# A change to a kernel

A Trainium2 kernel in raw Bass. Each change is traced through the code before it is run; then its result is given, and at the end why.

## The inputs

The reference program's inputs, by name, type and shape:

~~~text
x: float32 [1250, 512]
src: int32 [40000]
dst: int32 [40000]
L0_gnn_w_self: float32 [512, 512]
L0_gnn_w_neigh: float32 [512, 512]
L0_gnn_bias: float32 [512]
L0_gnn_gamma: float32 [512]
L0_gnn_beta: float32 [512]
L0_mix_w_qkv: float32 [512, 1536]
L0_mix_proj_mat: float32 [8, 64, 64]
L0_mix_w_proj: float32 [512, 512]
L0_mix_b_proj: float32 [512]
L0_ffn_ln_scale: float32 [512]
L0_ffn_ln_bias: float32 [512]
L0_ffn_shared_in_w: float32 [2048, 512]
L0_ffn_shared_out_w: float32 [512, 1024]
L0_ffn_shared_out_b: float32 [512]
L0_ffn_expert_in_w: float32 [2048, 512]
L0_ffn_expert_out_weight: float32 [8, 512, 1024]
L0_ffn_expert_out_bias: float32 [8, 512]
L0_ffn_group_gate_w: float32 [2, 512]
L0_ffn_expert_gate_w: float32 [8, 512]
L0_ffn_group_bias: float32 [2]
L0_ffn_expert_bias: float32 [8]
~~~

## The kernel

This version passes the check below. Parts that the changes do not touch are left out, as marked.

~~~python
from contextlib import ExitStack
import numpy as np
import concourse.bass as bass
from concourse import mybir
F32 = mybir.dt.float32
F16 = mybir.dt.float16
I32 = mybir.dt.int32
ALU = mybir.AluOpType
ACT = mybir.ActivationFunctionType
AX = mybir.AxisListType
NODES = 1250
EDGES = 40000
DIM = 512
HEADS = 8
HD = DIM // HEADS
HID = 1024
EXP = 8
EPG = 4
P = 125
TILES = NODES // P
C = DIM // 128
J = HID // 128
PAIRS = HEADS // 2
ETILES = EDGES // P
BLK = 125
NBLK = NODES // BLK
SUB = 25
SUBS = BLK // SUB
NSUB = NODES // SUB
CH = 8
KEYS = SUB * TILES
ROUNDS = ETILES // CH
EXTRA = NBLK * (ROUNDS - 1)
ITEMS = EXTRA + 1
FIX = NBLK - 1
G0 = 4
NFIX = FIX * SUBS
EW = ETILES + CH * (ROUNDS + 1)
RING = 4
KRING = 4
ROUND = 1.5 * 2.0 ** 23
EPS = 1e-5
WS = 256.0
HS = 16.0
NSLOT = 8
NSTG = 2
GROUPS = [(0, 4), (4, 4), (8, 2)]
MEANS = [(0, 1, 2), (3, 4, 5), (6, 7), (8, 9)] + [()] * 8
PARTS = [(0, 112), (112, P)]
U_V, U_PROJ, U_SELF, U_NEIGH = 0, 1, 2, 3
U_EIN, U_SIN, U_EXP = 4, 8, 12
U_SOUT = U_EXP + 2 * EXP
UNITS = U_SOUT + 2
TOPK = 2
ST = 128
NT = (TOPK * NODES - EXP) // ST + EXP
NG = NT + 1
ROWW = 2 * HID
def unit_needs(u):
    if u < NSLOT - 2:
        return None
    old = u - NSLOT
    for last, what in ((-1, ("q_mm", 3 * PAIRS)), (U_V, ("kv_mm", TILES)), (U_PROJ, ("pr_mm", TILES)), (U_NEIGH, ("gn_mm", TILES)), (U_EIN + 3, ("eh_mm", 2 * TILES)),
                       (U_SIN + 3, ("h_mm", 3 * J))):
        if old <= last:
            return what
    return "expert", (old - U_EXP) // 2
def build(nc, a, out):
    with ExitStack() as ctx:
        def sb(name, shape, dt=F32):
            return ctx.enter_context(nc.sbuf_tensor(name, shape, dt))
        def sem(name):
            return ctx.enter_context(nc.semaphore(name))
        PS = ctx.enter_context(nc.psum_tensor("banks", [128, 8, 512], F32))
        ps = [PS[:, i, :] for i in range(8)]
# ... lines 76 to 78 left out
        xT = sb("xT", [128, 2, C, NODES], F16)
        nacc, nagg = 2 * NBLK * DIM, 2 * C * NODES
        big = sb("big", [128, nacc + nagg], F16)
        W = sb("W", [128, NSLOT, 2, 2048], F16)
        stg = sb("stg", [128, NSTG, 2048])
        aggacc = big[:, 0:nacc].bitcast(F32).rearrange("p (b d) -> p b d", b=NBLK)
        qphi = big[:, 0:2 * PAIRS * NODES].bitcast(F32).rearrange("p (r n) -> p r n", r=PAIRS)
        scr = big[:, nacc:nacc + nagg].bitcast(F32)
        aggT = big[:, nacc:nacc + nagg].rearrange("p (s c n) -> p s c n", s=2, c=C)
        hT = big[:, 0:2 * J * NODES].rearrange("p (s j n) -> p s j n", s=2, j=J)
        wqk = stg[:, :, :].rearrange("p u n -> p (u n)").rearrange("p (k n) -> p k n", k=8)
        Wqp = W[:, NSLOT - 2:NSLOT, :, :].rearrange("p k s (c n) -> p s k c n", c=C)
        mscr = xnf[:, :, :].rearrange("p t d -> p (t d)")
# ... lines 92 to 100 left out
        def scr_v(t):
            return stv[:, t % 2, :].rearrange("p (r n) -> p r n", r=PAIRS)
        def attn(t):
            return mscr[0:P, 512 * (t % 2):512 * (t % 2) + 512].rearrange("p (z n) -> p z n", z=2)
        def attT(t):
            return mscr[:, 1024 + 1000 * (t % 2):2024 + 1000 * (t % 2)].bitcast(F16)[:, 0:2 * C * P].rearrange(
                "p (s c n) -> p s c n", s=2, c=C)
# ... lines 108 to 112 left out
        kvbd = sb("kvbd", [128, PAIRS, 130])
# ... lines 114 to 127 left out
        L = sb("L", [P, TILES, 10])
# ... lines 129 to 158 left out
        CT = [half16[:, z * NODES:(z + 1) * NODES].rearrange("p (t d) -> p t d", t=TILES) for z in range(2)]
# ... lines 160 to 172 left out
        h_rows = nc.dram_tensor("h_rows", (NODES, ROWW), F16).ap()
        y_rows = nc.dram_tensor("y_rows", ((NT + 2) * ST, DIM), F32).ap()
        tok_of = nc.dram_tensor("tok_of", (NG * ST, 1), I32).ap()
# ... lines 176 to 183 left out
                 "k_mm", "kv_mm", "ring_free", "k_neg", "q_neg", "k_exp", "k_rel", "v_ev", "k_rdy", "kvacc_mm", "kvbd_rdy",
                 "q_mm", "q_exp", "q_rel", "q_rdy",
                 "at_mm", "at_z", "at_rdy", "tT_mm", "tT_h", "tT_rdy", "pr_mm", "pr_add",
                 "gn_mm", "gn_cp",
                 "y_rdy", "yT_mm", "yT_a", "yT_h", "yT_rdy", "gws_rdy", "v_ones", "gate_mm", "gt_req", "gt_exp", "cnt_rdy", "cntT_mm", "cntT_ev",
                 "eh_mm", "eh_silu", "eh_f", "eh_h", "eh_l", "rt_sel", "rt_mm", "tok_zero", "etab_rdy", "slots_rdy", "tok_put", "tok_ld",
                 "g_rdy", "turned", "hg_h", "hg_l", "me_mm", "y_cp", "y_st",
                 "h_mm", "h_silu", "h_f", "h_h", "h_rdy", "so_mm", "so_add", "yg_use", "stored")
        S = {n: sem(n) for n in names}
        hr_st = [sem(f"hr_st{i}") for i in range(2)]
        g_in = [sem(f"g_in{i}") for i in range(2)]
        yg_in = [sem(f"yg_in{i}") for i in range(4)]
        stg_in = [sem(f"stg_in{i}") for i in range(NSTG)]
        block = ctx.enter_context(nc.Block())
        kvb = [ps[3], ps[5]]
        qb = [ps[0], ps[1], ps[2], ps[4]]
        turned = [PS[:, 2 * z:2 * z + 2, :].rearrange("p b (j n) -> p (b j) n", n=ST) for z in range(2)]
        sobank = [ps[i] for i in (5, 6, 7, 0, 1, 2, 3, 4)]
        def late_units(e):
            return range(U_EXP + 2 * e + 6, min(U_EXP + 2 * e + 8, UNITS))
        @block.sync
        def _(sp):
            sp.dma_start(scr[0:80, 3940:4440].bitcast(I32), a["dst"].rearrange("(p n) -> p n", p=80)).then_inc(S["ld_edges"], 16)
            for p0, p1 in PARTS:
                sp.dma_start(keyT[p0:p1, 0:ETILES].bitcast(I32), a["dstT"][p0:p1, :]).then_inc(S["ld_edges"], 16)
                sp.dma_start(scr[p0:p1, 3300:3300 + ETILES].bitcast(I32), a["srcT"][p0:p1, :]).then_inc(S["ld_edges"], 16)
            xv = a["x"].rearrange("(t p) d -> p t d", p=P)
            for g, (t0, nt) in enumerate(GROUPS):
                for p0, p1 in PARTS:
                    sp.dma_start(x[p0:p1, t0:t0 + nt, :], xv[p0:p1, t0:t0 + nt, :]).then_inc(S[f"ld_x{g}"], 16)
            sp.dma_start(wqk, a["wqkT"]).then_inc(S["ld_wqk"], 16)
            sp.wait_ge(S["pool_bd"], 1)
            for h in range(HEADS):
                r, o = h // 2, HD * (h % 2)
                sp.dma_start(projbd[o:o + HD, r, o:o + HD], a["proj_mat"][h]).then_inc(S["ld_bd"], 16)
            for z in range(2):
                sp.dma_start(ob[9 * z:9 * z + 9, :], a["ob"]).then_inc(S["ld_small"], 16)
# ... lines 221 to 241 left out
        def _(pool):
            n_ch = [0]
            def link(ins):
                n_ch[0] += 1
                ins.then_inc(S["pool_ch"], 1)
                pool.wait_ge(S["pool_ch"], n_ch[0])
# ... lines 248 to 252 left out
            g.iota(scr[0:16, 1088:1089].bitcast(I32), pattern=[[1, 1]], base=0, channel_multiplier=1).then_inc(S["iota_rdy"], 1)
            g.iota(scr[0:NBLK, 1300:1300 + EXTRA].bitcast(I32), pattern=[[1, EXTRA]], base=0, channel_multiplier=0).then_inc(S["iota_rdy"], 1)
            link(g.memset(ident[:, :], 0.0))
            link(g.memset(tri[:, :], 0.0))
# ... lines 257 to 262 left out
            g.memset(projbd[:, :, :], 0.0).then_inc(S["pool_bd"], 1)
            g.memset(kvbd[:, :, :], 0.0).then_inc(S["pool_const"], 1)
            g.memset(ones16[:, :], 1.0).then_inc(S["pool_const"], 1)
            g.iota(kbase[:, :].bitcast(I32), pattern=[[KEYS, NSUB]], base=0, channel_multiplier=0).then_inc(S["iota_rdy"], 1)
# ... lines 267 to 270 left out
            def rows_low(t):
                pool.wait_ge(S["xs_h"], t + 1)
                g.tensor_tensor(xs[:, 1, t, :], xn[:, t, :], xs[:, 0, t, :], ALU.subtract).then_inc(S["xs_l"], 1)
            def wp_low(n):
                k = (n + 4) % 8
                pool.wait_ge(S["wp_h"], n + 1)
                sl = slice((k % 4) * 128, (k % 4) * 128 + 128)
                g.tensor_tensor(Wqp[:, 1, k // 4, :, sl], wps[n].rearrange("p (c n) -> p c n", c=C), Wqp[:, 0, k // 4, :, sl],
                                ALU.subtract).then_inc(S["wp_rdy"], 1)
# ... lines 280 to 312 left out
            def gather(i):
                g.indirect_dma_start(hg[i % 2], None, h_rows, bass.IndirectOffsetOnAxis(ap=tokidx[:, i:i + 1], axis=0)
                                     ).then_inc(g_in[i % 2], 16)
            def gathered(i):
                pool.wait_ge(g_in[i % 2], 16 * (i // 2 + 1))
                pool.nop().then_inc(S["g_rdy"], 1)
# ... lines 319 to 355 left out
        def _(act):
            s = nc.scalar
            def unit(u):
                act.wait_ge(stg_in[u % NSTG], 16 * (u // NSTG + 1))
                what = unit_needs(u)
                if what and what[0] == "expert":
                    act.wait_ge(S["me_mm"], ends[what[1]] + 1)
                elif what:
                    act.wait_ge(S[what[0]], what[1])
                s.activation(W[:, u % NSLOT, 0, :], stg[:, u % NSTG, :], ACT.Copy, scale=WS).then_inc(S["w_h"], 1)
            sq = [0]
            def sqrts(t0, nt):
                sq[0] += 1
                act.wait_ge(S["sq_req"], sq[0])
                s.activation(rs[:, 1, t0:t0 + nt], rs[:, 0, t0:t0 + nt], ACT.Sqrt).then_inc(S["sq_done"], 1)
            act.wait_ge(S["pool_const"], 1)
            s.activation(ident16[:, :], ident[:, :], ACT.Copy).then_inc(S["id_rdy"], 1)
            def rows_high(t):
                act.wait_ge(S["xn_rdy"], t + 1)
                s.activation(xs[:, 0, t, :], xn[:, t, :], ACT.Copy).then_inc(S["xs_h"], 1)
            def xT_out(t):
                act.wait_ge(S["xT_mm"], t + 1)
                s.activation(xT[:, :, :, t * P:(t + 1) * P],
                             PS[:, 2 * (t % 2):2 * (t % 2) + 2, 0:C * P].rearrange("p s (c n) -> p s c n", c=C), ACT.Copy).then_inc(S["xT_rdy"], 1)
            def wp_out(n):
                act.wait_ge(S["wp_mm"], n + 1)
                s.activation(wps[n], ps[6 + n % 2][:, :], ACT.Copy, scale=WS).then_inc(S["wp_a"], 1)
            def wp_high(n):
                k = (n + 4) % 8
                act.wait_ge(S["wp_a"], n + 1)
                s.activation(Wqp[:, 0, k // 4, :, (k % 4) * 128:(k % 4) * 128 + 128],
                             wps[n].rearrange("p (c n) -> p c n", c=C), ACT.Copy).then_inc(S["wp_h"], 1)
            sqrts(*GROUPS[0])
            for t in range(4):
# ... lines 390 to 416 left out
            def counts_out(i, q):
                n = min(2, SUBS - 2 * q)
                s.activation(CT[i % 2][:, :, 2 * SUB * q:2 * SUB * q + SUB * n],
                             ps[q][:, 0:n * KEYS].rearrange("p (d t) -> p t d", t=TILES), ACT.Copy).then_inc(S["ct_rdy"], 1)
            def aggregate_out(i):
                act.wait_ge(S["agg_mm"], i + 1)
                if i == 0:
                    act.wait_ge(S["wp_rdy"], 8)
                s.activation(aggacc[0:BLK, i, :], ps[4][0:BLK, :], ACT.Copy).then_inc(S["agg_ev"], 1)
            def key_phi(t):
                o = 1024 * (t % 2)
                if t == 0:
                    act.wait_ge(S["xs_l"], TILES)
                act.wait_ge(S["k_mm"], t + 1)
                if t >= 2:
                    act.wait_ge(S["k_rdy"], t - 1)
                s.activation(mscr[0:P, o:o + 512], ps[6][0:P, :], ACT.Relu, scale=-1 / WS).then_inc(S["k_neg"], 1)
                s.activation(mscr[0:P, o + 512:o + 1024], ps[6][0:P, :], ACT.Relu, scale=1 / WS).then_inc(S["k_rel"], 1)
                act.wait_ge(S["k_neg"], t + 1)
                s.activation(mscr[0:P, o:o + 512], mscr[0:P, o:o + 512], ACT.Exp, scale=-1.0).then_inc(S["k_exp"], 1)
            def value_out(t):
                act.wait_ge(S["kv_mm"], t + 1)
                if t >= 2:
                    act.wait_ge(S["kvacc_mm"], t - 1)
                s.activation(scr_v(t)[:, :, 0:128], ps[7][0:P, :].rearrange("p (r n) -> p r n", r=PAIRS), ACT.Copy,
                             scale=1 / WS).then_inc(S["v_ev"], 1)
            for g in range(NFIX):
                i, j = g // SUBS, g % SUBS
                if j in (1, 3, 4):
                    act.wait_ge(S["oh_used"], g + 1)
                    if j == 1 and i >= 2:
                        act.wait_ge(S["agg_mm"], i - 1)
                        act.wait_ge(S["deg_a"], i - 1)
                    counts_out(i, j // 2)
                if j == 4 and i:
                    aggregate_out(i - 1)
                if g >= G0 and (g - G0) % 4 == 0 and g < G0 + 4 * TILES:
                    key_phi((g - G0) // 4)
                if g >= G0 and (g - G0) % 4 == 2 and g < G0 + 4 * TILES:
                    value_out((g - G0) // 4)
            aggregate_out(FIX - 1)
            act.wait_ge(S["tab_rdy"], 1)
            items = act.value_load(tab[0:1, 2 * ITEMS:2 * ITEMS + 1], min_val=1, max_val=ITEMS)
            with act.Fori(0, items) as i:
                for q in range(3):
                    n = min(2, SUBS - 2 * q)
                    act.wait_ge(S["x_used"], i * SUBS + min(2 * q + 2, SUBS))
                    s.activation(CT[0][:, :, 2 * SUB * q:2 * SUB * q + SUB * n],
                                 ps[q][:, 0:n * KEYS].rearrange("p (d t) -> p t d", t=TILES), ACT.Copy).then_inc(S["x_ct"], 1)
            def means_T(b):
                act.wait_ge(S["aT_mm"], b + 1)
                s.activation(aggT[:, 0, :, b * BLK:(b + 1) * BLK], ps[6 + b % 2][:, 0:C * BLK].rearrange("p (c n) -> p c n", c=C),
                             ACT.Copy).then_inc(S["aT_h"], 1)
            n = 0
            for t0, nt in GROUPS:
                for r in range(PAIRS):
                    o, w = 1024 * (n % 2), nt * P
                    act.wait_ge(S["q_mm"], n + 1)
                    if n >= 2:
                        act.wait_ge(S["q_rdy"], n - 1)
                    else:
                        act.wait_ge(S["k_rdy"], TILES)
                    s.activation(mscr[:, o:o + w], qb[n % 4][:, 0:w], ACT.Relu, scale=-1 / WS).then_inc(S["q_neg"], 1)
                    s.activation(mscr[:, o + 512:o + 512 + w], qb[n % 4][:, 0:w], ACT.Relu, scale=1 / WS).then_inc(S["q_rel"], 1)
                    act.wait_ge(S["q_neg"], n + 1)
                    s.activation(mscr[:, o:o + w], mscr[:, o:o + w], ACT.Exp, scale=-1.0).then_inc(S["q_exp"], 1)
                    for b in (range(3), range(3, NBLK))[n] if n < 2 else ():
                        means_T(b)
                    if n in (4, 8):
                        unit(n // 4)
                    n += 1
            for t in range(TILES):
                act.wait_ge(S["tT_mm"], t + 1)
                if t >= 2:
                    act.wait_ge(S["pr_mm"], t - 1)
                s.activation(attT(t)[:, 0], ps[6 + t % 2][:, 0:C * P].rearrange("p (c n) -> p c n", c=C), ACT.Copy).then_inc(S["tT_h"], 1)
                if 1 <= t <= 6:
                    unit(2 + t)
            def gnn_out(t):
                act.wait_ge(S["gn_mm"], t + 1)
                s.copy(xn[:, t, :], ps[t % 4][0:P, :]).then_inc(S["gn_cp"], 1)
            def yT_high(n):
                (t0, nt), c = GROUPS[n // C], n % C
                o, w = 512 * (n % 2), nt * P
                act.wait_ge(S["yT_mm"], n + 1)
                if n >= 2:
                    act.wait_ge(S["yT_rdy"], n - 1)
                s.activation(ysc[:, o:o + w], ps[6 + n % 2][:, 0:w], ACT.Identity, scale=lnsb[:, 0, c:c + 1],
                             bias=lnsb[:, 1, c:c + 1]).then_inc(S["yT_a"], 1)
                act.wait_ge(S["yT_a"], n + 1)
                s.activation(xT[:, 0, c, t0 * P:t0 * P + w], ysc[:, o:o + w], ACT.Copy).then_inc(S["yT_h"], 1)
            def hid_e(t, us=(0, 1)):
                for u in us:
                    n = 2 * t + u
                    act.wait_ge(S["eh_mm"], n + 1)
                    if n >= 2:
                        act.wait_ge(S["eh_f"], n - 1)
                    s.activation(mscr[0:P, 512 * u:512 * (u + 1)], ps[2 * u][0:P, :], ACT.Silu, scale=1 / WS).then_inc(S["eh_silu"], 1)
                    act.wait_ge(S["eh_f"], n + 1)
                    if t >= 2 and u == 0:
                        act.wait_ge(hr_st[t % 2], 16 * (t // 2))
                    s.activation(hrow[t % 2][:, 512 * u:512 * (u + 1)], mscr[0:P, 1024 + 512 * u:1536 + 512 * u],
                                 ACT.Copy).then_inc(S["eh_h"], 1)
            act.wait_ge(S["tok_zero"], 2)
            act.dma_start(tok_of.rearrange("(p i) o -> p (i o)", p=128), zero_i[:, :]).then_inc(S["y_st"], 16)
# ... lines 522 to 560 left out
            act.wait_ge(S["gt_req"], 1)
            s.activation(gt[:, 1], gt[:, 0], ACT.Exp).then_inc(S["gt_exp"], 1)
            for t in range(5, TILES):
                hid_e(t)
# ... lines 565 to 587 left out
            def high(i):
                act.wait_ge(S["turned"], i + 1)
                s.activation(hgT[:, bass.ds(i % 2, 1), 0].rearrange("p z j n -> p (z j) n"), turned[0], ACT.Copy).then_inc(S["hg_h"], 1)
            def result(i):
                act.wait_ge(S["me_mm"], i + 1)
                act.wait_ge(S["y_st"], 16 * i + 16)
                s.activation(yb, ps[4][:, :], ACT.Copy).then_inc(S["y_cp"], 1)
                act.wait_ge(S["y_cp"], i + 1)
                act.dma_start(y_rows[bass.ds(i * ST, ST), :], yb).then_inc(S["y_st"], 16)
# ... lines 597 to 610 left out
        def _(dve):
# ... lines 612 to 614 left out
            def link(ins):
                n_ch[0] += 1
                ins.then_inc(S["dve_ch"], 1)
                dve.wait_ge(S["dve_ch"], n_ch[0])
            def unit(u):
                dve.wait_ge(S["w_h"], u + 1)
                v.scalar_tensor_tensor(out=W[:, u % NSLOT, 1, :], in0=stg[:, u % NSTG, :], scalar=WS,
                                       in1=W[:, u % NSLOT, 0, :], op0=ALU.mult, op1=ALU.subtract).then_inc(S["w_rdy"], 1)
            sq = [0]
            def rsqrt(k, var, eps, t0, nt):
                r = [rs[:, j, t0:t0 + nt] for j in range(8)]
                link(v.tensor_scalar(r[0], var, eps, None, ALU.add))
                sq[0] += 1
                v.tensor_scalar(r[2], r[0], -0.5, None, ALU.mult).then_inc(S["sq_req"], 1)
                dve.wait_ge(S["sq_done"], sq[0])
                link(v.reciprocal(r[3], r[1]))
                link(v.tensor_tensor(r[4], r[3], r[3], ALU.mult))
                link(v.tensor_tensor(r[4], r[4], r[2], ALU.mult))
                link(v.scalar_tensor_tensor(out=r[k], in0=r[4], scalar=1.5, in1=r[3], op0=ALU.add, op1=ALU.mult))
            def stats(src, t0, nt, ready=None):
                for t in range(t0, t0 + nt):
                    if ready is not None:
                        dve.wait_ge(S[ready], t + 1)
                    ins = v.bn_stats(st[:, t, :], src[:, t, :])
                link(ins)
                for t in range(t0, t0 + nt):
                    ins = v.bn_aggr(mv[:, t, :], st[:, t, :])
                link(ins)
            def norm(g):
                t0, nt = GROUPS[g]
                dve.wait_ge(S[f"ld_x{g}"], 16 * len(PARTS))
                stats(x, t0, nt)
                rsqrt(5, mv[:, t0:t0 + nt, 1], EPS, t0, nt)
                for t in range(t0, t0 + nt):
                    v.tensor_scalar(xn[:, t, :], x[:, t, :], mv[:, t, 0:1], rs[:, 5, t:t + 1], ALU.subtract,
                                    ALU.mult).then_inc(S["xn_rdy"], 1)
# ... lines 651 to 700 left out
            def start_of(g):
                return dve.value_load(first[0:1, g:g + 1], min_val=0, max_val=ETILES)
            def keys(g, k0):
                v.tensor_tensor(srel[g % KRING], srcP[:, bass.ds(k0, CH)], kbase[:, 0:1].to_broadcast([P, CH]), ALU.add)
                v.tensor_tensor(krel[g % KRING], keyT[:, bass.ds(k0, CH)], kbase[:, g:g + 1].to_broadcast([P, CH]),
                                ALU.subtract).then_inc(S["key_rdy"], 1)
            def onehots(z, k):
                wide = [P, CH // 2, KEYS, 2]
                v.tensor_tensor(oht[z % RING], iotaK.unsqueeze(1).to_broadcast(wide),
                                krel[k].rearrange("p (a b) -> p a b", b=2).unsqueeze(2).to_broadcast(wide), ALU.is_equal)
                wide = [P, CH // 2, 128, 2]
                return v.tensor_tensor(ohp[z % RING], iotaP.unsqueeze(1).to_broadcast(wide),
                                       srel[k].rearrange("p (a b) -> p a b", b=2).unsqueeze(2).to_broadcast(wide), ALU.is_equal)
            def extras_col():
                v.tensor_scalar(rounds, rounds, -1.0, None, ALU.add).then_inc(S["ex_row"], 1)
# ... lines 716 to 729 left out
            def extras_table():
                dve.wait_ge(S["ex_sum"], 2)
                v.memset(tab[0:1, 0:1], 0)
                v.memset(tab[0:1, ITEMS:ITEMS + 1], NBLK - 1)
                v.tensor_copy(tab[0:1, 1:ITEMS], kvb[0][0:1, 0:EXTRA])
                v.tensor_copy(tab[0:1, ITEMS + 1:2 * ITEMS], kvb[1][0:1, 0:EXTRA])
                link(v.tensor_reduce(scr[0:1, 2640:2641], rounds, AX.X, ALU.add))
                v.tensor_scalar(tab[0:1, 2 * ITEMS:2 * ITEMS + 1], scr[0:1, 2640:2641], 1.0, None, ALU.add).then_inc(S["tab_rdy"], 1)
# ... lines 738 to 741 left out
            def key_sum(t):
                o = 1024 * (t % 2)
                dve.wait_ge(S["k_exp"], t + 1)
                if t >= 2:
                    dve.wait_ge(S["kvacc_mm"], t - 1)
                v.scalar_tensor_tensor(out=kph[:, t % 2, :], in0=mscr[0:P, o:o + 512], scalar=1.0, in1=mscr[0:P, o + 512:o + 1024],
                                       op0=ALU.mult, op1=ALU.add).then_inc(S["k_rdy"], 1)
            for g in range(NFIX):
                if g >= RING:
                    dve.wait_ge(S["oh_used"], g - RING + 1)
                elif g == RING - 1:
                    dve.wait_ge(S["wp_rdy"], 8)
                if g + 1 < NFIX:
                    if g + 1 >= KRING:
# ... lines 756 to 763 left out
                if g == 2:
                    dve.wait_ge(S["ex_col"], 1)
                    v.tensor_copy(scr[0:NBLK, 2632:2633], kvb[0][0:NBLK, 0:1]).then_inc(S["ex_col"], 1)
                    dve.wait_ge(S["xs_l"], TILES)
                    v.memset(stv.rearrange("p b (r n) -> p (b r) n", n=129)[:, :, 128:129], 1.0).then_inc(S["v_ones"], 1)
# ... lines 769 to 774 left out
                if g >= G0 + 2 and (g - G0) % 4 == 2 and g < G0 + 4 * TILES:
                    key_sum((g - G0) // 4)
            v.memset(aggacc[0:BLK, FIX, :], 0.0).then_inc(S["x_add"], 1)
            v.memset(cntacc[:, :], 0.0).then_inc(S["x_add"], 1)
            items = dve.value_load(tab[0:1, 2 * ITEMS:2 * ITEMS + 1], min_val=1, max_val=ITEMS)
            with dve.Fori(0, items) as i:
# ... lines 781 to 800 left out
                dve.wait_ge(S["agg_ev"], FIX)
                v.tensor_tensor(aggacc[0:BLK, bass.ds(b, 1), :], ps[4][0:BLK, :].unsqueeze(1), aggacc[0:BLK, bass.ds(b, 1), :], ALU.add).then_inc(S["x_add"], 1)
                v.tensor_tensor(cntacc[:, bass.ds(b, 1)], cntacc[:, bass.ds(b, 1)], kvb[0][0:BLK, 420:421], ALU.add).then_inc(S["x_add"], 1)
                dve.wait_ge(S["x_add"], i * 2 + 2 + 2)
            dve.wait_ge(S["deg_mm"], FIX)
            link(v.tensor_tensor(cntacc[:, 0:FIX], kvb[0][0:BLK, 400:400 + FIX], cntacc[:, 0:FIX], ALU.add))
            v.memset(tab[0:1, 0:1], 0).then_inc(S["ring_free"], 1)
            link(v.tensor_scalar(cntacc[:, :], cntacc[:, :], 1.0, None, ALU.max))
            link(v.reciprocal(cntacc[:, :], cntacc[:, :]))
            for b in range(NBLK):
                v.tensor_scalar(aggacc[0:BLK, b, :], aggacc[0:BLK, b, :], cntacc[:, b:b + 1], None, ALU.mult).then_inc(S["an_rdy"], 1)
            def means_T(b):
                dve.wait_ge(S["aT_h"], b + 1)
                v.tensor_tensor(aggT[:, 1, :, b * BLK:(b + 1) * BLK], ps[6 + b % 2][:, 0:C * BLK].rearrange("p (c n) -> p c n", c=C),
                                aggT[:, 0, :, b * BLK:(b + 1) * BLK], ALU.subtract).then_inc(S["aT_rdy"], 1)
            for b in range(NBLK):
                means_T(b)
            n = 0
            for t0, nt in GROUPS:
                for r in range(PAIRS):
                    o, w = 1024 * (n % 2), nt * P
                    dve.wait_ge(S["q_exp"], n + 1)
                    v.scalar_tensor_tensor(out=qphi[:, r, t0 * P:t0 * P + w], in0=mscr[:, o:o + w], scalar=1.0,
                                           in1=mscr[:, o + 512:o + 512 + w], op0=ALU.mult, op1=ALU.add).then_inc(S["q_rdy"], 1)
                    n += 1
                    if n in (5, 9):
                        unit(n // 4)
                    if n == 2:
                        dve.wait_ge(S["kvacc_mm"], TILES)
                        for z in range(2):
                            kv2 = kvb[z][:, 0:258].rearrange("p (r n) -> p r n", r=2)
                            for h in range(2):
                                q = slice(HD * h, HD * h + HD)
                                v.tensor_copy(kvbd[q, 2 * z:2 * z + 2, HD * h:HD * h + HD], kv2[q, :, HD * h:HD * h + HD]).then_inc(S["kvbd_rdy"], 1)
                                v.tensor_copy(kvbd[q, 2 * z:2 * z + 2, 128 + h:129 + h], kv2[q, :, 128:129]).then_inc(S["kvbd_rdy"], 1)
            def att(t):
                for z in range(2):
                    pa = ps[2 * (t % 2) + z][0:P, 0:260].rearrange("p (r n) -> p r n", r=2)
                    zz = rs[:, 6 + t % 2, 4 * z:4 * z + 4].rearrange("p (r h) -> p r h", r=2)
                    if z == 0:
                        dve.wait_ge(S["at_mm"], t + 1)
                    v.reciprocal(zz, pa[:, :, 128:130]).then_inc(S["at_z"], 1)
                for z in range(2):
                    dve.wait_ge(S["at_z"], 2 * t + z + 1)
                    if t >= 2 and z == 0:
                        dve.wait_ge(S["tT_mm"], t - 1)
                    pa = ps[2 * (t % 2) + z][0:P, 0:260].rearrange("p (r n) -> p r n", r=2)
                    zz = rs[:, 6 + t % 2, 4 * z:4 * z + 4].rearrange("p (r h) -> p r h", r=2)
                    v.tensor_tensor(attn(t)[:, z].rearrange("p (r h n) -> p r h n", r=2, h=2),
                                    pa[:, :, 0:128].rearrange("p r (h n) -> p r h n", h=2),
                                    zz.unsqueeze(3).to_broadcast([P, 2, 2, HD]), ALU.mult).then_inc(S["at_rdy"], 1)
            def attT_low(t):
                dve.wait_ge(S["tT_h"], t + 1)
                v.tensor_tensor(attT(t)[:, 1], ps[6 + t % 2][:, 0:C * P].rearrange("p (c n) -> p c n", c=C), attT(t)[:, 0],
                                ALU.subtract).then_inc(S["tT_rdy"], 1)
            def mix_add(t):
                dve.wait_ge(S["pr_mm"], t + 1)
                dve.wait_ge(S["bp_add"], t + 1)
                v.scalar_tensor_tensor(out=x[:, t, :], in0=ps[4 + t % 2][0:P, :], scalar=1 / WS, in1=x[:, t, :],
                                       op0=ALU.mult, op1=ALU.add).then_inc(S["pr_add"], 1)
            def constants():
# ... lines 862 to 874 left out
                v.scalar_tensor_tensor(out=ob16, in0=ob16, scalar=tri[0:18, 9:10], in1=ob[:, :], op0=ALU.mult, op1=ALU.add)
            dve.wait_ge(S["q_rdy"], 3 * PAIRS)
            for t in range(TILES + 2):
                if t < TILES:
# ... lines 879 to 915 left out
            def yT_low(n):
                (t0, nt), c = GROUPS[n // C], n % C
                o, w = 512 * (n % 2), nt * P
                dve.wait_ge(S["yT_h"], n + 1)
                v.tensor_tensor(xT[:, 1, c, t0 * P:t0 * P + w], ysc[:, o:o + w], xT[:, 0, c, t0 * P:t0 * P + w],
                                ALU.subtract).then_inc(S["yT_rdy"], 1)
            def hid_e(t, us=(0, 1)):
                for u in us:
                    n = 2 * t + u
                    dve.wait_ge(S["eh_silu"], n + 1)
                    if n >= 2:
                        dve.wait_ge(S["eh_l"], n - 1)
                    v.scalar_tensor_tensor(out=mscr[0:P, 1024 + 512 * u:1536 + 512 * u], in0=ps[2 * u + 1][0:P, :], scalar=HS / WS,
                                           in1=mscr[0:P, 512 * u:512 * (u + 1)], op0=ALU.mult, op1=ALU.mult).then_inc(S["eh_f"], 1)
# ... lines 930 to 960 left out
            def G(k):
                return gt[:, k]
            def bc(ap):
                return ap.to_broadcast([P, TILES, EPG])
# ... lines 965 to 1084 left out
        def _(pe):
            te = nc.tensor
            def split3(dst, lhs, rhs, n, first, last, between=None):
                for c in range(n):
                    for k, (sl, sr) in enumerate(((0, 0), (0, 1), (1, 0))):
                        ins = te.matmul(dst, lhs(sl, c), rhs(sr, c), start=(first and c == 0 and k == 0),
                                        stop=(last and c == n - 1 and k == 2))
                        if between is not None:
                            between(3 * c + k)
                return ins
            def add_bias(dst):
                te.matmul(dst, ones16[0:2, 0:P], rows16[:, :], start=True, stop=False)
            def unitv(u):
                return lambda s, c: W[:, (u + c // 4) % NSLOT, s, (c % 4) * 512:(c % 4) * 512 + 512]
            def turn_x(t):
                pe.wait_ge(S["xs_h"], t + 1)
                pe.wait_ge(S["xs_l"], t + 1)
                if t >= 2:
                    pe.wait_ge(S["xT_rdy"], t - 1)
                for s in range(2):
                    for c in range(C):
                        ins = te.matmul(ps[2 * (t % 2) + s][:, c * P:(c + 1) * P], xs[:, s, t, c * 128:(c + 1) * 128], ident16[0:P, 0:P],
                                        start=True, stop=True)
                ins.then_inc(S["xT_mm"], 1)
            def fold(n):
                k = (n + 4) % 8
                if n >= 2:
                    pe.wait_ge(S["wp_a"], n - 1)
                for c in range(C):
                    ins = te.matmul(ps[6 + n % 2][:, c * 128:(c + 1) * 128], wqk[:, k, c * 128:(c + 1) * 128], projbd[:, k % 4, :],
                                    start=True, stop=True)
                ins.then_inc(S["wp_mm"], 1)
# ... lines 1117 to 1136 left out
            def count(q, h, z, ready):
                for a in range(CH // 2):
                    for b in range(2):
                        ins = te.matmul(ps[q][:, h * KEYS:(h + 1) * KEYS], ohp[z][:, a, :, b], oht[z][:, a, :, b],
                                        start=(a == 0 and b == 0), stop=(a == CH // 2 - 1 and b == 1))
                ins.then_inc(ready, 1)
            def spread(z, ts=range(TILES)):
                for t in ts:
                    for s in range(2):
                        ins = te.matmul(ps[4][0:BLK, :], CT[z][0:P, t, :], xs[:, s, t, :], start=(t == 0 and s == 0), stop=(t == TILES - 1 and s == 1))
                return ins
            def degrees(i):
                pe.wait_ge(S["deg_rdy"], i + 1)
                te.matmul(kvb[0][0:BLK, 400 + i:401 + i], degt[i % 2], ones16[0:P, 0:1], start=(i == 0), stop=True, skip_group_check=True).then_inc(S["deg_mm"], 1)
            def xl(t):
                return lambda s, c: xT[:, s, c, t * P:(t + 1) * P]
            def kvacc(t):
                if t == 0:
                    pe.wait_ge(S["v_ones"], 1)
                    pe.wait_ge(S["tab_rdy"], 1)
                pe.wait_ge(S["k_rdy"], t + 1)
                pe.wait_ge(S["v_ev"], t + 1)
                for r in range(PAIRS):
                    ins = te.matmul(kvb[r // 2][:, (r % 2) * 129:(r % 2) * 129 + 129], kph[:, t % 2, r * 128:(r + 1) * 128],
                                    scr_v(t)[:, r, :], start=(t == 0 and r % 2 == 0), stop=(t == TILES - 1), skip_group_check=True)
                ins.then_inc(S["kvacc_mm"], 1)
            def keys_mm(t):
                if t == 0:
                    pe.wait_ge(S["wp_rdy"], 4)
                else:
                    pe.wait_ge(S["k_rel"], t)
                split3(ps[6][0:P, :], xl(t), lambda s, c: Wqp[:, s, 1, c, :], C, True, True).then_inc(S["k_mm"], 1)
            def values_mm(t):
                if t == 0:
                    pe.wait_ge(S["w_rdy"], U_V + 1)
                else:
                    pe.wait_ge(S["v_ev"], t)
                split3(ps[7][0:P, :], xl(t), unitv(U_V), C, True, True).then_inc(S["kv_mm"], 1)
            pe.wait_ge(S["xT_rdy"], TILES)
            pe.wait_ge(S["pool_const"], 6)
            pe.wait_ge(S["first_rdy"], 1)
            pe.wait_ge(S["ex_row"], 1)
            for g in range(NFIX):
# ... lines 1180 to 1184 left out
                if g == 1:
                    pe.wait_ge(S["ex_row"], 2)
                    te.matmul(kvb[0][0:NBLK, 0:1], scr[0:1, 2610:2610 + NBLK], one[0:1, 0:1], start=True, stop=True).then_inc(S["ex_col"], 1)
                if g == 3:
                    pe.wait_ge(S["ex_col"], 2)
                    te.matmul(kvb[0][0:NBLK, 0:1], tri[0:NBLK, 0:NBLK], scr[0:NBLK, 2632:2633], start=True, stop=True).then_inc(S["ex_pre"], 1)
                if g == 6:
                    pe.wait_ge(S["ex_sum"], 1)
                    te.matmul(kvb[0][0:1, 0:EXTRA], ones[0:NBLK, 0:1], mk1, start=True, stop=True)
                    te.matmul(kvb[1][0:1, 0:EXTRA], ones[0:NBLK, 0:1], mk0, start=True, stop=True).then_inc(S["ex_sum"], 1)
                if i:
                    if j == 0:
# ... lines 1197 to 1199 left out
                    part = spread((i - 1) % 2, range(2 * j, 2 * j + 2))
                    if j == SUBS - 1:
                        part.then_inc(S["agg_mm"], 1)
                        degrees(i - 1)
                if g >= G0 and (g - G0) % 4 == 0 and g < G0 + 4 * TILES:
                    keys_mm((g - G0) // 4)
                if g >= G0 and (g - G0) % 4 == 2 and g < G0 + 4 * TILES:
                    values_mm((g - G0) // 4)
                    if g > G0 + 2:
                        kvacc((g - G0) // 4 - 1)
            pe.wait_ge(S["ct_rdy"], 3 * FIX)
            pe.wait_ge(S["agg_ev"], FIX - 1)
            spread((FIX - 1) % 2).then_inc(S["agg_mm"], 1)
            degrees(FIX - 1)
            kvacc(TILES - 1)
            pe.wait_ge(S["tab_rdy"], 1)
            pe.wait_ge(S["agg_ev"], FIX)
            items = pe.value_load(tab[0:1, 2 * ITEMS:2 * ITEMS + 1], min_val=1, max_val=ITEMS)
            with pe.Fori(0, items) as i:
                for j in range(SUBS):
                    pe.wait_ge(S["x_oh"], i * SUBS + (j + 1))
                    count(j // 2, j % 2, (NFIX + j) % RING, S["x_used"])
                pe.wait_ge(S["x_ct"], i * 3 + 3)
                pe.wait_ge(S["x_add"], i * 2 + 2)
                spread(0)
                for t in range(TILES):
                    ins = te.matmul(kvb[0][0:BLK, 420:421], CT[0][0:P, t, :], ones16[0:P, 0:1], start=(t == 0), stop=(t == TILES - 1))
                ins.then_inc(S["x_mm"], 1)
            def means_T(b):
                pe.wait_ge(S["an_rdy"], b + 1)
                if b >= 2:
                    pe.wait_ge(S["aT_rdy"], b - 1)
                for c in range(C):
                    ins = te.transpose(ps[6 + b % 2][:, c * BLK:(c + 1) * BLK], aggacc[0:BLK, b, c * 128:(c + 1) * 128], ident[0:BLK, 0:BLK])
                ins.then_inc(S["aT_mm"], 1)
            pe.wait_ge(S["wp_rdy"], 8)
            n = 0
            for t0, nt in GROUPS:
                for r in range(PAIRS):
                    if n >= 4:
                        pe.wait_ge(S["q_rel"], n - 3)
                    split3(qb[n % 4][:, 0:nt * P], lambda s, c: Wqp[:, s, 0, c, r * 128:(r + 1) * 128],
                           lambda s, c: xT[:, s, c, t0 * P:(t0 + nt) * P], C, True, True).then_inc(S["q_mm"], 1)
                    for b in MEANS[n]:
                        means_T(b)
                    n += 1
            pe.wait_ge(S["kvbd_rdy"], 8)
            def att(t):
                for g, (t0, nt) in enumerate(GROUPS):
                    if t == t0:
                        pe.wait_ge(S["q_rdy"], PAIRS * (g + 1))
                if t < 2:
                    pe.wait_ge(S["q_rel"], 3 * PAIRS - 2 + 2 * t)
                if t >= 2:
                    pe.wait_ge(S["at_rdy"], 2 * (t - 1))
                for r in range(PAIRS):
                    ins = te.matmul(ps[2 * (t % 2) + r // 2][0:P, (r % 2) * 130:(r % 2) * 130 + 130],
                                    qphi[:, r, t * P:(t + 1) * P], kvbd[:, r, :], start=True, stop=True)
                ins.then_inc(S["at_mm"], 1)
            def att_turn(t):
                pe.wait_ge(S["at_rdy"], 2 * t + 2)
                if t >= 2:
                    pe.wait_ge(S["tT_rdy"], t - 1)
                for c in range(C):
                    ins = te.transpose(ps[6 + t % 2][:, c * P:(c + 1) * P], attn(t)[:, c // 2, (c % 2) * 128:(c % 2) * 128 + 128],
                                       ident[0:P, 0:P])
                ins.then_inc(S["tT_mm"], 1)
            def project(t):
                pe.wait_ge(S["tT_rdy"], t + 1)
                if t >= 2:
                    pe.wait_ge(S["pr_add"], t - 1)
                split3(ps[4 + t % 2][0:P, :], lambda s, c: attT(t)[:, s, c, :], unitv(U_PROJ), C, True, True).then_inc(S["pr_mm"], 1)
            pe.wait_ge(S["w_rdy"], U_PROJ + 1)
            for t in range(TILES + 2):
# ... lines 1274 to 1279 left out
            def gnn(t):
                if t >= 4:
                    pe.wait_ge(S["gn_cp"], t - 3)
                d = ps[t % 4][0:P, :]
                add_bias(d)
                split3(d, xl(t), unitv(U_SELF), C, False, False)
                split3(d, lambda s, c: aggT[:, s, c, t * P:(t + 1) * P], unitv(U_NEIGH), C, False, True).then_inc(S["gn_mm"], 1)
            def yT(n):
                (t0, nt), c = GROUPS[n // C], n % C
                pe.wait_ge(S["y_rdy"], t0 + nt)
                if n >= 2:
                    pe.wait_ge(S["yT_a"], n - 1)
                for t in range(t0, t0 + nt):
                    ins = te.transpose(ps[6 + n % 2][:, (t - t0) * P:(t - t0 + 1) * P], xn[:, t, c * 128:(c + 1) * 128], ident[0:P, 0:P])
                ins.then_inc(S["yT_mm"], 1)
            def gate(n):
                t, c, part = n // (2 * C), n // 2 % C, n % 2
                w = 20 - 10 * part
                ins = te.matmul(ps[5][0:P, 20 * t:20 * t + w], xl(t)(part, c), gws[:, c].rearrange("p s n -> p (s n)")[:, 0:w],
                                start=(c == 0 and part == 0), stop=(c == C - 1 and part == 1), skip_group_check=True)
                if n == 2 * C * TILES - 1:
                    ins.then_inc(S["gate_mm"], 1)
            def hid_e(t, us=(0, 1), gates=False):
                def between(m):
                    for n in (2 * m, 2 * m + 1):
                        if n < 2 * C * TILES:
                            gate(n)
                for u in us:
# ... lines 1308 to 1314 left out
                    ins.then_inc(S["eh_mm"], 1)
            pe.wait_ge(S["aT_rdy"], NBLK)
            pe.wait_ge(S["w_rdy"], U_NEIGH + 1)
            pe.wait_ge(S["gws_rdy"], 1)
# ... lines 1319 to 1367 left out
            def turn(rows):
                for s in range(2):
                    for j in range(J):
                        ins = te.matmul(turned[s][:, j, :], rows(s * HID + j * 128), ident16[:, :], start=True, stop=True)
                ins.then_inc(S["turned"], 1)
# ... lines 1373 to 1411 left out
    def rows(w):
        return np.transpose(np.reshape(w, (-1, 128, w.shape[1])), (1, 0, 2))
    def units(w):
        w = rows(w)
        return [np.reshape(w[:, c:c + 4], (128, 2048)) for c in range(0, w.shape[1], 4)]
# ... lines 1417 to 1437 left out
def kernel(**inputs):
# ... lines 1439 to 1442 left out
    for name, w in arrays(**inputs).items():
        w = np.ascontiguousarray(w)
        given[f"in_{name}"] = w
        aps[name] = nc.dram_tensor(f"in_{name}", w.shape, mybir.dt.from_np(w.dtype), kind="ExternalInput").ap()
    out = nc.dram_tensor("out_x", (NODES, DIM), F32, kind="ExternalOutput").ap()
# ... lines 1448 to 1451 left out
~~~

## The check

Each version is built for the chip and then run in the instruction-level simulator with its race detector on. The run must end, and the outputs must be finite and agree with the reference within bounds. A version can fail by a data race, a semaphore race, a deadlock, NaN or inf, wrong values, a read of memory that it has not written, or a refusal by the build. The simulator fills memory that was never written with NaN and refuses most reads of bytes that still belong to an earlier tile.

## Change 1, to the kernel above

~~~diff
--- before.py
+++ after.py
@@ -45,7 +45,9 @@
 NSLOT = 8
 NSTG = 2
 GROUPS = [(0, 4), (4, 4), (8, 2)]
-MEANS = [(0, 1, 2), (3, 4, 5), (6, 7), (8, 9)] + [()] * 8
+MEANS = [()] * 4 + [(0, 1, 2), (3, 4, 5), (6, 7), (8, 9)] + [()] * 4
+QLEAD = 4
+QUNITS = [(t0, nt, r) for t0, nt in GROUPS for r in range(PAIRS)]
 PARTS = [(0, 112), (112, P)]
 U_V, U_PROJ, U_SELF, U_NEIGH = 0, 1, 2, 3
 U_EIN, U_SIN, U_EXP = 4, 8, 12
@@ -196,7 +198,7 @@
         stg_in = [sem(f"stg_in{i}") for i in range(NSTG)]
         block = ctx.enter_context(nc.Block())
         kvb = [ps[3], ps[5]]
-        qb = [ps[0], ps[1], ps[2], ps[4]]
+        qb = [ps[6], ps[7], ps[6], ps[7]] + 2 * [ps[0], ps[1], ps[2], ps[4]]
         turned = [PS[:, 2 * z:2 * z + 2, :].rearrange("p b (j n) -> p (b j) n", n=ST) for z in range(2)]
         sobank = [ps[i] for i in (5, 6, 7, 0, 1, 2, 3, 4)]
         def late_units(e):
@@ -455,6 +457,23 @@
                 if g >= G0 and (g - G0) % 4 == 2 and g < G0 + 4 * TILES:
                     value_out((g - G0) // 4)
             aggregate_out(FIX - 1)
+            def means_T(b):
+                act.wait_ge(S["aT_mm"], b + 1)
+                s.activation(aggT[:, 0, :, b * BLK:(b + 1) * BLK], ps[6 + b % 2][:, 0:C * BLK].rearrange("p (c n) -> p c n", c=C),
+                             ACT.Copy).then_inc(S["aT_h"], 1)
+            def query_phi(n):
+                o, w = 1024 * (n % 4), QUNITS[n][1] * P
+                act.wait_ge(S["q_mm"], n + 1)
+                if n == 0:
+                    act.wait_ge(S["kvacc_mm"], TILES)
+                if n >= 4:
+                    act.wait_ge(S["q_rdy"], n - 3)
+                s.activation(mscr[:, o:o + w], qb[n][:, 0:w], ACT.Relu, scale=-1 / WS).then_inc(S["q_neg"], 1)
+                s.activation(mscr[:, o + 512:o + 512 + w], qb[n][:, 0:w], ACT.Relu, scale=1 / WS).then_inc(S["q_rel"], 1)
+                act.wait_ge(S["q_neg"], n + 1)
+                s.activation(mscr[:, o:o + w], mscr[:, o:o + w], ACT.Exp, scale=-1.0).then_inc(S["q_exp"], 1)
+            for n in range(QLEAD):
+                query_phi(n)
             act.wait_ge(S["tab_rdy"], 1)
             items = act.value_load(tab[0:1, 2 * ITEMS:2 * ITEMS + 1], min_val=1, max_val=ITEMS)
             with act.Fori(0, items) as i:
@@ -463,28 +482,12 @@
                     act.wait_ge(S["x_used"], i * SUBS + min(2 * q + 2, SUBS))
                     s.activation(CT[0][:, :, 2 * SUB * q:2 * SUB * q + SUB * n],
                                  ps[q][:, 0:n * KEYS].rearrange("p (d t) -> p t d", t=TILES), ACT.Copy).then_inc(S["x_ct"], 1)
-            def means_T(b):
-                act.wait_ge(S["aT_mm"], b + 1)
-                s.activation(aggT[:, 0, :, b * BLK:(b + 1) * BLK], ps[6 + b % 2][:, 0:C * BLK].rearrange("p (c n) -> p c n", c=C),
-                             ACT.Copy).then_inc(S["aT_h"], 1)
-            n = 0
-            for t0, nt in GROUPS:
-                for r in range(PAIRS):
-                    o, w = 1024 * (n % 2), nt * P
-                    act.wait_ge(S["q_mm"], n + 1)
-                    if n >= 2:
-                        act.wait_ge(S["q_rdy"], n - 1)
-                    else:
-                        act.wait_ge(S["k_rdy"], TILES)
-                    s.activation(mscr[:, o:o + w], qb[n % 4][:, 0:w], ACT.Relu, scale=-1 / WS).then_inc(S["q_neg"], 1)
-                    s.activation(mscr[:, o + 512:o + 512 + w], qb[n % 4][:, 0:w], ACT.Relu, scale=1 / WS).then_inc(S["q_rel"], 1)
-                    act.wait_ge(S["q_neg"], n + 1)
-                    s.activation(mscr[:, o:o + w], mscr[:, o:o + w], ACT.Exp, scale=-1.0).then_inc(S["q_exp"], 1)
-                    for b in (range(3), range(3, NBLK))[n] if n < 2 else ():
-                        means_T(b)
-                    if n in (4, 8):
-                        unit(n // 4)
-                    n += 1
+            for b in range(NBLK):
+                means_T(b)
+            for n in range(QLEAD, 3 * PAIRS):
+                query_phi(n)
+                if n in (5, 9):
+                    unit(n // 4)
             for t in range(TILES):
                 act.wait_ge(S["tT_mm"], t + 1)
                 if t >= 2:
@@ -815,24 +818,22 @@
                                 aggT[:, 0, :, b * BLK:(b + 1) * BLK], ALU.subtract).then_inc(S["aT_rdy"], 1)
             for b in range(NBLK):
                 means_T(b)
-            n = 0
-            for t0, nt in GROUPS:
-                for r in range(PAIRS):
-                    o, w = 1024 * (n % 2), nt * P
-                    dve.wait_ge(S["q_exp"], n + 1)
-                    v.scalar_tensor_tensor(out=qphi[:, r, t0 * P:t0 * P + w], in0=mscr[:, o:o + w], scalar=1.0,
-                                           in1=mscr[:, o + 512:o + 512 + w], op0=ALU.mult, op1=ALU.add).then_inc(S["q_rdy"], 1)
-                    n += 1
-                    if n in (5, 9):
-                        unit(n // 4)
-                    if n == 2:
-                        dve.wait_ge(S["kvacc_mm"], TILES)
-                        for z in range(2):
-                            kv2 = kvb[z][:, 0:258].rearrange("p (r n) -> p r n", r=2)
-                            for h in range(2):
-                                q = slice(HD * h, HD * h + HD)
-                                v.tensor_copy(kvbd[q, 2 * z:2 * z + 2, HD * h:HD * h + HD], kv2[q, :, HD * h:HD * h + HD]).then_inc(S["kvbd_rdy"], 1)
-                                v.tensor_copy(kvbd[q, 2 * z:2 * z + 2, 128 + h:129 + h], kv2[q, :, 128:129]).then_inc(S["kvbd_rdy"], 1)
+            for n in range(3 * PAIRS):
+                (t0, nt, r), o = QUNITS[n], 1024 * (n % 4)
+                w = nt * P
+                dve.wait_ge(S["q_exp"], n + 1)
+                v.scalar_tensor_tensor(out=qphi[:, r, t0 * P:t0 * P + w], in0=mscr[:, o:o + w], scalar=1.0,
+                                       in1=mscr[:, o + 512:o + 512 + w], op0=ALU.mult, op1=ALU.add).then_inc(S["q_rdy"], 1)
+                if n in (6, 10):
+                    unit(n // 4)
+                if n == 3:
+                    dve.wait_ge(S["kvacc_mm"], TILES)
+                    for z in range(2):
+                        kv2 = kvb[z][:, 0:258].rearrange("p (r n) -> p r n", r=2)
+                        for h in range(2):
+                            q = slice(HD * h, HD * h + HD)
+                            v.tensor_copy(kvbd[q, 2 * z:2 * z + 2, HD * h:HD * h + HD], kv2[q, :, HD * h:HD * h + HD]).then_inc(S["kvbd_rdy"], 1)
+                            v.tensor_copy(kvbd[q, 2 * z:2 * z + 2, 128 + h:129 + h], kv2[q, :, 128:129]).then_inc(S["kvbd_rdy"], 1)
             def att(t):
                 for z in range(2):
                     pa = ps[2 * (t % 2) + z][0:P, 0:260].rearrange("p (r n) -> p r n", r=2)
@@ -1212,6 +1213,21 @@
             spread((FIX - 1) % 2).then_inc(S["agg_mm"], 1)
             degrees(FIX - 1)
             kvacc(TILES - 1)
+            def query_mm(n):
+                t0, nt, r = QUNITS[n]
+                if n == 0:
+                    pe.wait_ge(S["wp_rdy"], 8)
+                    pe.wait_ge(S["k_rel"], TILES)
+                if n == 1:
+                    pe.wait_ge(S["v_ev"], TILES)
+                if n in (2, 3):
+                    pe.wait_ge(S["q_rel"], n - 1)
+                if n >= 8:
+                    pe.wait_ge(S["q_rel"], n - 3)
+                split3(qb[n][:, 0:nt * P], lambda s, c: Wqp[:, s, 0, c, r * 128:(r + 1) * 128],
+                       lambda s, c: xT[:, s, c, t0 * P:(t0 + nt) * P], C, True, True).then_inc(S["q_mm"], 1)
+            for n in range(QLEAD):
+                query_mm(n)
             pe.wait_ge(S["tab_rdy"], 1)
             pe.wait_ge(S["agg_ev"], FIX)
             items = pe.value_load(tab[0:1, 2 * ITEMS:2 * ITEMS + 1], min_val=1, max_val=ITEMS)
@@ -1232,17 +1248,10 @@
                 for c in range(C):
                     ins = te.transpose(ps[6 + b % 2][:, c * BLK:(c + 1) * BLK], aggacc[0:BLK, b, c * 128:(c + 1) * 128], ident[0:BLK, 0:BLK])
                 ins.then_inc(S["aT_mm"], 1)
-            pe.wait_ge(S["wp_rdy"], 8)
-            n = 0
-            for t0, nt in GROUPS:
-                for r in range(PAIRS):
-                    if n >= 4:
-                        pe.wait_ge(S["q_rel"], n - 3)
-                    split3(qb[n % 4][:, 0:nt * P], lambda s, c: Wqp[:, s, 0, c, r * 128:(r + 1) * 128],
-                           lambda s, c: xT[:, s, c, t0 * P:(t0 + nt) * P], C, True, True).then_inc(S["q_mm"], 1)
-                    for b in MEANS[n]:
-                        means_T(b)
-                    n += 1
+            for n in range(QLEAD, 3 * PAIRS):
+                query_mm(n)
+                for b in MEANS[n]:
+                    means_T(b)
             pe.wait_ge(S["kvbd_rdy"], 8)
             def att(t):
                 for g, (t0, nt) in enumerate(GROUPS):
~~~

### Trace

1. The diff, hunk by hunk.
- Constants: `MEANS` moves to n = 4..7; `QLEAD = 4` and `QUNITS` (12 tuples) are new.
- Banks: `qb` becomes 6, 7, 6, 7, then 0, 1, 2, 4 twice.
- ACT: `means_T` is defined earlier; `query_phi` uses four `mscr` slots of 1024 floats; units 0..3 run before the ACT `Fori`, and the rest after all ten `means_T`. Weight units are issued after n = 5 and 9.
- DVE: four slots; `unit` after n = 6 and 10; the `kvbd` copies after n = 3.
- PE: `query_mm` 0..3 before the `Fori`, 4..11 after it, with means interleaved.

2. Indices. `QUNITS` lists groups outermost and r innermost, as the old nest did. `qb` has 4 + 8 = 12 entries and `MEANS` has 4 + 4 + 4 = 12. Slot n%4 ends at 3·1024 + 512 + 500 = 4084. `attT(1)` already slices `mscr` up to 3024, and `mscr` flattens `xnf`, which stands for TILES·DIM = 5120 columns per partition by the `xn[:, t, :]` use; its declaration is left out. The offset formula is the same on ACT and DVE. Width w is 500 or 250, and exactly what is read is written.

3. Are the first query banks free? Query 0 writes `ps[6]`, last written by `keys_mm(9)`. ACT reads it with the `k_neg` and then the `k_rel` activation; PE waits `k_rel` 10. The Trainium skill (PSUM page) calls the ScalarE queue strict FIFO, and the later `k_rel` read is the one waited on, the same pairing by which `keys_mm(t)` reuses this bank. Query 1 writes `ps[7]` after `v_ev` 10, which is the last `value_out`. Both closed.

4. Queries 2 and 3 reuse `ps[6]` and `ps[7]`. The code waits `q_rel` n-1, so 1 and 2: both reads of queries 0 and 1 are behind those values. Operands: `wp_rdy` 8 covers the r = 0..3 folded weights, and `xT_rdy` TILES was waited at the top of PE.

5. Can `means_T(0)` overwrite `ps[6]` while ACT still reads query 2? PE has no direct wait on `q_rel` 3 there. PE leaves its `Fori` only after at least one trip with `pe.wait_ge(S["x_ct"], i * 3 + 3)`, since `min_val=1`. The `x_ct` activations stand in ACT's queue behind all four `query_phi`. ACT also waited `q_neg` 4 and then issued the Exp of unit 3 before them. `x_ct` 3 therefore lies behind the reads of `ps[6]` and `ps[7]`. The suspicion closes on that line.

6. Queries 4..7 take no `q_rel` wait. Banks 0, 1 and 2 held extra counts, read by the `x_ct` copies; the last trip's `x_ct` wait covers them. Query 7 uses `ps[4]`, which DVE reads in the extras loop with the aggacc add. Before query 7, PE ran `means_T(0)` with `pe.wait_ge(S["an_rdy"], b + 1)`. DVE emits `an_rdy` after its loop, whose end waits `x_add` i·2 + 4. That read is finished.

7. Later reuse: query 8 goes to `ps[0]` and waits `q_rel` 5, which is query 4. Query 9 waits 6, query 10 waits 7, query 11 waits 8; the banks match 1, 2 and 4. `att(0)` waits `q_rel` 10 for banks 0 and 1 (units 8, 9). `att(1)` waits 12, covering bank 2 (unit 10). `att_turn` uses banks 6 and 7 long after the DVE `aT_rdy` reads, ordered through `at_rdy`.

8. SBUF: `query_phi(0)` writes slot 0 while keys or values might still live in `xnf`. The old wait was `k_rdy` TILES. The new one is `kvacc_mm` TILES; PE's `kvacc(9)` itself waits `k_rdy` 10 and `v_ev` 10, so it is stronger. The DVE reads by `key_sum` are thus finished. Slots 2 and 3 reach columns 2048..4084. Old `xn` reads ended with `xs_l` TILES, waited by ACT at `key_phi(0)`. `stv` is initialised only after `xs_l` TILES, which suggests it shares `xnf`. Its matmul readers end with `kvacc_mm` TILES, so this too is covered. The alias lines 92 to 100 are left out, so another tenant of columns 2048..4084 used in the extras loop cannot be excluded; no printed line shows one.

9. Slot reuse: unit 4 goes to slot 0 after `q_rdy` 1; unit 11 goes to slot 3 after `q_rdy` 8, which is DVE's read of unit 7. The Exp reads its own Relu output after `q_neg` n+1, and DVE waits `q_exp` n+1. The `q_rel` operand that DVE also reads was issued before the Exp in ACT's queue, as it was before the change. Closed.

10. `qphi` covers big[0:10000] and `aggacc` covers 10240, so an early `qphi` write would destroy means. Only `mscr` is written early; DVE's `qphi` loop still follows its ten `means_T`. `means_T(9)` waits `aT_h` 10, behind `aT_mm` 10, so all transposes have read `aggacc`. `aggT` over `scr` is likewise still written only after `an_rdy`.

11. Deadlock before the loops. ACT at `query_phi(0)` waits `kvacc_mm` 10. PE's `kvacc(9)` needs `tab_rdy`, `k_rdy` 10 and `v_ev` 10. The last `value_out(9)` is at g = 42 < 45, before this point, and `tab_rdy` does not depend on the new ACT lines as printed. `query_mm(2)` then needs `q_rel` 1, which ACT supplies. ACT needs `q_mm` up to 4, which PE issues before its `Fori`. No cycle.

12. Deadlock after the loops. ACT waits `aT_mm` 1..10 before `query_phi(4)`. PE runs query 4, means 0..2, query 5, means 3..5, query 6, means 6, 7, query 7, means 8, 9. None of these queries waits on `q_rel`. `means_T(b)` for b ≥ 2 waits `aT_rdy` b-1, supplied by ACT and DVE in step. Query 8 then waits `q_rel` 5, which ACT reaches after means 9 given `q_rdy` 1. DVE has `q_exp` 1..4 ready, so it supplies `q_rdy` 1..4. Closed.

13. Weight units: ACT `unit(1)` after n = 5, DVE `unit(1)` after its n = 6. DVE n = 6 needs `q_exp` 7, which ACT reaches after `unit(1)` with `q_rdy` 3. ACT `unit(2)` follows n = 9 and DVE takes it after n = 10. Units 1 and 2 have no slot wait; units 6 and 7 wait `q_mm` 12, still the total count, so `Wqp` stays intact. The SP lines feeding `stg` are left out, but in ACT's order both units move only past added query work that does not need them.

14. `kvbd`: the copies come after DVE n = 3 with `kvacc_mm` 10. Eight increments remain, and PE waits 8 before `att`. PE's extras writes to `kvb[0]` column 420 are finished, since DVE has left its loop. Operand kinds are unchanged: ScalarE reads PSUM into SBUF, and the matmuls write fp32 with at most 500 columns.

15. Weighing: every bank, slot and semaphore traced is ordered. The riskiest new access is `means_T(0)` into `ps[6]` after query 2, closed by `pe.wait_ge(S["x_ct"], i * 3 + 3)` together with ACT queue order. The residual doubt is an unseen tenant of the upper `xnf` columns. The forecast is a pass.

Verdict before the run: it passes the check (chance of passing: 84 in 100).

### Result

The version passed the check. It also gave the right result on a Trainium2 chip.

## Why change 1 passed

A near version failed with a data race:

~~~text
RaceCondition: Single-core race (core 0)
WRITE(big) without proper synchronization with prior op WRITE(big) which is DVE instruction #317, but this WRITE is only synchronized with DVE instructions through #316.
Prior Instruction I-3627 : DVE TensorScalarPtr wait:S[dve_ch]>=54 out=[dt.float32@big_set:[[10120, 125], [1, 512]]] in=[dt.float32@big_set:[[10120, 125], [1, 512]], dt.float32@etabs_set+1140:[[1250, 125], [1, 1]]] op0=AluOpType.mult reverse0=False op1=AluOpType.bypass reverse1=False apply_transpose=False is_tensor_scalar_addr=False is_scalar_tensor_tensor=False is_tensor_tensor_scan=False negate_second_output=False  update:S[an_rdy]++1
[cut]
~~~

From that version to this one:

~~~diff
--- before.py
+++ after.py
@@ -46,5 +46,5 @@
 NSTG = 2
 GROUPS = [(0, 4), (4, 4), (8, 2)]
-MEANS = [()] * 5 + [(0, 1, 2), (3, 4, 5), (6, 7), (8, 9)] + [()] * 3
+MEANS = [()] * 4 + [(0, 1, 2), (3, 4, 5), (6, 7), (8, 9)] + [()] * 4
 QLEAD = 4
 QUNITS = [(t0, nt, r) for t0, nt in GROUPS for r in range(PAIRS)]
@@ -483,8 +483,8 @@
                     s.activation(CT[0][:, :, 2 * SUB * q:2 * SUB * q + SUB * n],
                                  ps[q][:, 0:n * KEYS].rearrange("p (d t) -> p t d", t=TILES), ACT.Copy).then_inc(S["x_ct"], 1)
+            for b in range(NBLK):
+                means_T(b)
             for n in range(QLEAD, 3 * PAIRS):
                 query_phi(n)
-                for b in MEANS[n]:
-                    means_T(b)
                 if n in (5, 9):
                     unit(n // 4)
@@ -817,4 +817,6 @@
                 v.tensor_tensor(aggT[:, 1, :, b * BLK:(b + 1) * BLK], ps[6 + b % 2][:, 0:C * BLK].rearrange("p (c n) -> p c n", c=C),
                                 aggT[:, 0, :, b * BLK:(b + 1) * BLK], ALU.subtract).then_inc(S["aT_rdy"], 1)
+            for b in range(NBLK):
+                means_T(b)
             for n in range(3 * PAIRS):
                 (t0, nt, r), o = QUNITS[n], 1024 * (n % 4)
@@ -823,6 +825,4 @@
                 v.scalar_tensor_tensor(out=qphi[:, r, t0 * P:t0 * P + w], in0=mscr[:, o:o + w], scalar=1.0,
                                        in1=mscr[:, o + 512:o + 512 + w], op0=ALU.mult, op1=ALU.add).then_inc(S["q_rdy"], 1)
-                for b in MEANS[n]:
-                    means_T(b)
                 if n in (6, 10):
                     unit(n // 4)
~~~

The tightest place is `big`. `qphi` takes big[0:10000] and `aggacc` takes big[0:10240], so each `qphi` write lands on means. On DVE the loop `for b in range(NBLK):` / `means_T(b)` stands before the first `qphi` write, and each trip waits `dve.wait_ge(S["aT_h"], b + 1)`. ACT raised `aT_h` after `aT_mm`, and PE raised `aT_mm` after waiting `an_rdy` b+1. The wait therefore covers both the DVE scaling of block b and the transposes that read it.

The near version called `means_T` inside the query loop, with `MEANS[n]` empty for n = 0 to 4. With `q_exp` available early from `QLEAD`, DVE wrote `qphi` straight after the `an_rdy` multiplies. The message names instruction #317, the `mult` in place on `big` that raises `an_rdy`, and says the later write is synchronised only through #316. That later write is likely the first `scalar_tensor_tensor` into `qphi`. The deciding rule, that two overlapping DVE writes need synchronization between them, comes from the message. From the code, nothing there ordered PE's transposes before the early `qphi` writes either; no message reports that pair.

The early work itself writes only `mscr` and banks 6 and 7. PE's `x_ct` wait orders their reads before `means_T` reuses those banks.

The trace in hindsight. The forecast was right. Step 10 decided it: it found the overlap of `qphi` and `aggacc` and named DVE's ten `means_T` as the barrier. It argued from the PE transposes; the DVE write pair in the message is closed by the same `aT_h` chain, through `an_rdy`.



Step 8 leaves another tenant of the upper `mscr` columns open and only infers that `stv` shares `xnf`; steps 11 and 13 rest partly on left-out lines for `tab_rdy` and the `stg` loads. The clean simulator run settles these doubts for the checker. The chip run gave the right result, which does not prove the ordering on every schedule.

To carry over. When work is moved earlier into a buffer that overlays another, check that the first overlaying write waits on a chain covering both the old data's last readers and its last writer, even a writer on the same engine.
